# AdaLN grouped-query causal attention block followed by top-two mixture of experts

A Trainium2 kernel in raw Bass, and a series of changes to it. Each change is traced through the code, then its result is given.

The kernel normalises and modulates two batches of 1024 tokens, runs causal attention with 16 query heads over 4 key groups, then a gated mixture of 8 experts. Each operand of `product` is split into a high and a low part, and `product` accumulates three matmuls in PSUM. Per batch the keys and values pass through the two halves of `raw`: Vector writes a half, ACT cuts its high part, and another subtraction cuts its low part. Pool cuts the query and output weights of each head, and SP then streams the next head into the single buffers `wq_raw` and `wo_raw`. All ordering between the queues comes from counting semaphores such as `kv_raw`, `kv_hi`, `k_cut`, `wq_cut` and `moe_mm`.

## The inputs

The reference program's inputs, by name, type and shape:

~~~text
L0_attn_x: float32 [2, 1024, 256]
L0_attn_wq: float32 [256, 2048]
L0_attn_bq: float32 [2048]
L0_attn_wkv: float32 [256, 1024]
L0_attn_bkv: float32 [1024]
L0_attn_wo: float32 [2048, 256]
L0_ffn_gate_w: float32 [8, 256]
L0_ffn_expert_w: float32 [8, 256, 256]
L0_ffn_expert_b: float32 [8, 256]
L0_c: float32 [2, 256]
L0_wmod: float32 [256, 1536]
~~~

## The kernel

This version passes the check below. Parts that the changes do not touch are left out, as marked.

~~~python
from contextlib import ExitStack
import numpy as np
import concourse.bass as bass
from concourse import mybir
F32 = mybir.dt.float32
F32R = mybir.dt.float32r
BF16 = mybir.dt.bfloat16
U32 = mybir.dt.uint32
ALU = mybir.AluOpType
ACT = mybir.ActivationFunctionType
AXIS_X = mybir.AxisListType.X
P = 128
B, T, E = 2, 1024, 256
G, QPG, D = 4, 4, 128
HEADS = G * QPG
KE = E // P
NT = T // P
CH = 512
NC = T // CH
TPC = CH // P
EXPERTS, O = 8, 256
EPS = 1e-5
SCALE = float(1.0 / np.sqrt(np.float32(D)))
MASKED = -3.0e38
FREE = 2
MIX = [0, 2, 1, 3, 4, 5, 6, 7]
BANK_READ = [max(MIX.index(2 * i), MIX.index(2 * i + 1)) + 1 for i in range(EXPERTS // 2)]
SA, CA, GA, SB, CB, GB = range(6)
STEPS = [(c, j) for c in range(NC) for j in range((c + 1) * TPC)]
NS = len(STEPS)
PT = 3
LAG = 2
LAST_STEP = [max(q for q in range(NS) if STEPS[q][0] == c) for c in range(NC)]
SECOND_HIDDEN = [0, 2, 4, 6]
FIRST_KEYS = 3
FIRST_TURN = 2
PIECES = []
# ... lines 38 to 45 left out
FIRST_PIECE = [next(q for q in range(NS) if PIECES[q][0] == i) for i in range(NT)]
def score_offset(i):
    w = (i + 1) * P
    return CH - PIECES[FIRST_PIECE[i]][2] if w > CH else 0
def prob_offset(i):
    return P * i * (i + 1) // 2
PROBS = prob_offset(NT)
# ... lines 53 to 62 left out
def adaln_block(nc, x, wq, bq, wkv, bkv, wo, gate_w, expert_w, expert_b, c_in, wmod, out):
    ctx = ExitStack()
    with ctx:
        def sem(name):
            return ctx.enter_context(nc.semaphore(name))
        top = [-(-nc.sbuf_base // 64) * 64]
        def at(name, shape, dt, offset):
            return nc.alloc_sbuf_tensor_at(name, shape, dt, offset=offset)
        def sb(name, shape, dt=F32):
            size = int(np.prod(shape[1:])) * (2 if dt == BF16 else 4)
            offset = top[0]
            top[0] = -(-(offset + size) // 32) * 32
            assert top[0] <= nc.sbuf_usable_end, (name, top[0], nc.sbuf_usable_end)
            return at(name, shape, dt, offset)
        def here():
            return top[0]
# ... lines 79 to 81 left out
        kv_at = here()
        k_hi = sb("k_hi", [P, G, T], F32R)
        k_lo = sb("k_lo", [P, G, T], F32R)
        v_hi = sb("v_hi", [P, NT, G, D], F32R)
        v_lo = sb("v_lo", [P, NT, G, D], F32R)
# ... lines 87 to 150 left out
        def moe(name, shape, dt=F32):
            offset = moe_top[0]
            moe_top[0] += -(-int(np.prod(shape[1:])) * 4 // 32) * 32
            assert moe_top[0] <= p_at + 8 * PROBS
            return at(name, shape, dt, offset)
# ... lines 156 to 181 left out
        ps_s = ctx.enter_context(nc.psum_tensor("ps_s", [P, 2, T], F32))
        ps_t = ctx.enter_context(nc.psum_tensor("ps_t", [P, 2, CH], F32))
        ps_o = ctx.enter_context(nc.psum_tensor("ps_o", [P, CH], F32))
        ps_m = ctx.enter_context(nc.psum_tensor("ps_m", [P, CH], F32))
        def kv_bank(u):
            return ps_s[:, (u % 4) // 2, (u % 2) * CH:(u % 2 + 1) * CH]
        def raw_of(u):
            return raw[:, (u if u < G * NC else u + 1) % 2, :]
        x_in = [sem(f"x_in{i}") for i in range(NC + B - 1)]
# ... lines 191 to 200 left out
        wkv_hi_set, wkv_lo_set = sem("wkv_hi_set"), sem("wkv_lo_set")
        kv_mm, kv_raw, kv_hi, k_cut, v_cut = sem("kv_mm"), sem("kv_raw"), sem("kv_hi"), sem("k_cut"), sem("v_cut")
        shift_set = sem("shift_set")
        acc_zero = sem("acc_zero")
# ... lines 205 to 239 left out
        def _(sp):
            sp.dma_start(c_rows[:, :], c_in).then_inc(c_in_set, 16)
            for c in range(NC):
                tiles = slice(c * TPC, (c + 1) * TPC)
                sp.dma_start(xs[:, tiles, :], x_tiles[:, tiles, :]).then_inc(x_in[c], 16)
            sp.dma_start(wkv_raw[:, :, :, :, :].rearrange("p k g two d -> p k (g two d)"), wkv_v).then_inc(wkv_in, 16)
# ... lines 246 to 248 left out
            for b in range(1, B):
                tiles = slice(b * NT, (b + 1) * NT)
                sp.dma_start(xs[:, tiles, :], x_tiles[:, tiles, :]).then_inc(x_in[NC + b - 1], 16)
            def load_head(n, r, g):
                if not (isinstance(n, int) and n == 0):
                    sp.wait_ge(wq_cut, n)
                sp.dma_start(wq_raw[:, :, :], wq_h[:, :, bass.ds(r + g * QPG, 1), :]
                             .rearrange("p k h d -> p k (h d)")).then_inc(wq_in, 16)
                if not (isinstance(n, int) and n == 0):
                    sp.wait_ge(wo_cut, n)
                sp.dma_start(wo_raw[:, :], wo_h[:, bass.ds(r + g * QPG, 1), :]
                             .rearrange("d h e -> d (h e)")).then_inc(wo_in, 16)
# ... lines 261 to 281 left out
            def store(n, par):
                sp.wait_ge(yout_set, n + 1)
                sp.dma_start(out_tiles[:, bass.ds(n, 1), :].rearrange("p n e -> p (n e)"),
                             y_out[:, par, :]).then_inc(out_done[par], 16)
# ... lines 286 to 295 left out
        def _(pool):
# ... lines 297 to 300 left out
            pool.affine_select(out=ident[:, :], in_=ident[:, :], compare_op=ALU.not_equal, fill=1.0, base=0,
                               pattern=[[-1, P]], channel_multiplier=1).then_inc(const_set, 1)
            pool.affine_select(out=ident_bf[:, :], in_=ident_bf[:, :], compare_op=ALU.not_equal, fill=1.0, base=0,
                               pattern=[[-1, P]], channel_multiplier=1).then_inc(const_set, 1)
            pool.affine_select(out=mask_bf[:, :], in_=mask_bf[:, :], compare_op=ALU.is_ge, fill=MASKED, base=0,
                               pattern=[[-1, P]], channel_multiplier=1).then_inc(const_set, 1)
            pool.memset(ones_row[:, :], 1.0).then_inc(const_set, 1)
            pool.memset(neg_half[:, :], -0.5).then_inc(const_set, 1)
            pool.iota(iota8[:, :], pattern=[[1, EXPERTS]], base=0, channel_multiplier=0,
                      allow_small_or_imprecise_dtypes=True).then_inc(const_set, 1)
            for z in (pz_hi, pz_lo):
                pool.memset(z[:, :].bitcast(F32), 0.0).then_inc(const_set, 1)
            pool.wait_ge(const_set, 5)
            def inverse_deviations(lo, hi, count):
                pool.wait_ge(var_set, count)
                pool.tensor_tensor(rstd[:, lo:hi], var_eps[:, lo:hi], neg_half[:, lo:hi],
                                   ALU.pow).then_inc(rstd_set, 1)
            for c in range(NC):
                inverse_deviations(c * TPC, (c + 1) * TPC, c + 1)
            def cut_wkv(b):
                for i, (hi, lo) in enumerate(((wk_hi, wk_lo), (wv_hi, wv_lo))):
                    for k in range(KE):
                        pool.wait_ge(wkv_hi_set, 4 * b + 2 * i + k + 1)
                        pool.tensor_tensor(lo[:, k, :, :], wkv_raw[:, k, :, i, :], hi[:, k, :, :].bitcast(F32),
                                           ALU.subtract).then_inc(wkv_lo_set, 1)
            def clear_sums(b):
                pool.wait_ge(ht_mm[b], NC * KE)
                pool.memset(acc[:, b * NT:(b + 1) * NT, :], 0.0).then_inc(acc_zero, 1)
            def values_lo(b):
                for j in range(NT):
                    pool.wait_ge(kv_hi, 16 * b + G * NC + j + 1)
                    pool.tensor_tensor(v_lo[:, j, :, :].rearrange("p g d -> p (g d)"), raw_of(G * NC + j),
                                       v_hi[:, j, :, :].rearrange("p g d -> p (g d)").bitcast(F32),
                                       ALU.subtract).then_inc(v_cut, 1)
            def second_hidden_lo():
                for u in range(NC * KE):
                    c, k = divmod(u, KE)
                    part = slice(T + c * CH, T + (c + 1) * CH)
                    pool.wait_ge(ht_hi[1], u + 1)
                    pool.tensor_tensor(h_lo[:, k, part], h1_raw[:, u % 2, :], h_hi[:, k, part].bitcast(F32),
                                       ALU.subtract).then_inc(ht_lo[1], 1)
            def cut_wq(n, par):
                pool.wait_ge(wq_in, (n + 1) * 16)
                if not (isinstance(n, int) and n < 2):
                    pool.wait_ge(q_mm, n * NC - 2)
                pool.sem_inc(seen_pool, 1)
                pool.tensor_scalar(wq_hi[par][:, :, :], wq_raw[:, :, :], 1.0, 1.0, ALU.mult, ALU.mult).then_inc(w_step, 1)
                pool.wait_ge(w_step, n * 2 + 1)
                pool.tensor_tensor(wq_lo[par][:, :, :], wq_raw[:, :, :], wq_hi[par][:, :, :].bitcast(F32),
                                   ALU.subtract).then_inc(wq_cut, 1)
            def cut_wo(n, par):
                pool.wait_ge(wo_in, (n + 1) * 16)
                if not (isinstance(n, int) and n < 2):
                    pool.wait_ge(y_mm, n * 4 - 4)
                pool.sem_inc(seen_pool, 1)
                pool.tensor_scalar(wo_hi[par][:, :], wo_raw[:, :], 1.0, 1.0, ALU.mult, ALU.mult).then_inc(w_step, 1)
                pool.wait_ge(w_step, n * 2 + 2)
                pool.tensor_tensor(wo_lo[par][:, :], wo_raw[:, :], wo_hi[par][:, :].bitcast(F32),
                                   ALU.subtract).then_inc(wo_cut, 1)
            for b in range(B):
                cut_wkv(b)
                cut_wq(b * HEADS, 0)
                cut_wo(b * HEADS, 0)
                cut_wq(b * HEADS + 1, 1)
                if b == 0:
                    pool.wait_ge(xn_set, NT)
                    inverse_deviations(0, NT, NC + 1)
                values_lo(b)
                clear_sums(b)
                cut_wo(b * HEADS + 1, 1)
                if b == 0:
                    second_hidden_lo()
                for g in range(2, G):
                    cut_wq(b * HEADS + g, g % 2)
                    cut_wo(b * HEADS + g, g % 2)
                with pool.Fori(1, QPG) as r:
                    for g in range(G):
                        cut_wq(r * G + (b * HEADS + g), g % 2)
                        cut_wo(r * G + (b * HEADS + g), g % 2)
            def row(n):
                return acc[:, bass.ds(n, 1), :].rearrange("p n e -> p (n e)")
            def residual(n, b):
                pool.tensor_tensor(row(n), row(n), gmod[:, b, 0, :], ALU.mult).then_inc(xga_set, 1)
                pool.wait_ge(xga_set, n + 1)
                pool.sem_inc(seen_pool, 1)
                pool.tensor_tensor(row(n), row(n), x_again[:, bass.ds(n, 1), :].rearrange("p n e -> p (n e)"),
                                   ALU.add).then_inc(x1_set, 1)
            def inverse_deviation(n, par):
                pool.wait_ge(ve2_set, n + 1)
                pool.tensor_tensor(rs2[:, par, :], ve2[:, par, :], neg_half[:, 0:1], ALU.pow).then_inc(rs2_set, 1)
            def hidden_lo(n, par):
                pool.wait_ge(h2_hi_set, n + 1)
                pool.tensor_tensor(h2_lo[par][:, :, :], h2[:, par, :, :], h2_hi[par][:, :, :].bitcast(F32),
                                   ALU.subtract).then_inc(h2_lo_set, 1)
            def finish(n, b, par, use):
                pool.wait_ge(out_done[par], use * 16 + 16)
                pool.wait_ge(mixed, (n + 2) * EXPERTS)
# ... lines 398 to 438 left out
        def _(pe):
            def product(out_ap, a, b, start, stop):
                nc.tensor.matmul(out_ap, a[1], b[0], start=start, stop=False)
                nc.tensor.matmul(out_ap, a[0], b[1], start=False, stop=False)
                return nc.tensor.matmul(out_ap, a[0], b[0], start=False, stop=stop)
# ... lines 444 to 460 left out
            def turn_normalised(u):
                c, k = divmod(u, KE)
                pe.wait_ge(xn_set, TPC * (c + 1))
                if u >= 2:
# ... lines 465 to 469 left out
            def turn_second(u):
                c, k = divmod(u, KE)
                pe.wait_ge(xn1_set, TPC * (c + 1))
                if u == 1:
# ... lines 474 to 491 left out
            def queries(n, par, b, c):
                pe.wait_ge(wq_cut, n + 1)
                tokens = slice(b * T + c * CH, b * T + (c + 1) * CH)
                for k in range(KE):
                    last = product(ps_m[:, :], (wq_hi[par][:, k, :], wq_lo[par][:, k, :]),
                                   (h_hi[:, k, tokens], h_lo[:, k, tokens]), k == 0, k == KE - 1)
                last.then_inc(q_mm, 1)
            def score_piece(n, par, g, q, first):
# ... lines 500 to 502 left out
                if q == FIRST_PIECE[i] and not (first and i < 2):
                    pe.wait_ge(exp_set, n * NT + (i - 1))
                rows = slice(i * P, (i + 1) * P)
                col = score_offset(i) + c0
                keys = slice(c0, c0 + w)
                last = product(ps_s[:, i % 2, col:col + w], (q_hi[par][:, rows], q_lo[par][:, rows]),
                               (k_hi[:, g, keys], k_lo[:, g, keys]), True, not ends)
                if ends:
                    diag = score_offset(i) + i * P
# ... lines 512 to 539 left out
            def project(n, par, c, pair):
                if pair == 0:
                    pe.wait_ge(o_lo_set, n * NC + (c + 1))
                    if c == 0:
                        pe.wait_ge(wo_cut, n + 1)
                for i in range(2):
                    rows = slice((2 * pair + i) * P, (2 * pair + i + 1) * P)
                    last = product(ps_m[:, i * E:(i + 1) * E], (o_hi[c][:, rows], o_lo[c][:, rows]),
                                   (wo_hi[par][:, :], wo_lo[par][:, :]), True, True)
                last.then_inc(y_mm, 1)
            def turn_weights(u):
                e2, k = divmod(u, KE)
                if u == 0:
                    pe.wait_ge(we_in, 16)
# ... lines 554 to 562 left out
            def modulation_rows(b, bank):
                pe.wait_ge(silu_b_set, 1)
                pe.wait_ge(gmod_in, 48)
                for m in range(2):
                    for k in range(KE):
                        last = pe.matmul(bank[:, m * E:(m + 1) * E], silu_b[:, k, b, :],
                                         gmod_w[:, k, m, :], start=k == 0, stop=k == KE - 1)
                last.then_inc(gmod_mm, 1)
            def turn_hidden(n, par, bank=None):
                if bank is None:
                    bank = ps_t[:, par, :]
                pe.wait_ge(xn2_set, n + 1)
                for k in range(KE):
                    last = pe.transpose(bank[:, k * P:(k + 1) * P], xn2[:, par, k * P:(k + 1) * P], ident[:, :])
                last.then_inc(h2_t, 1)
            def gate(n, par, bank=ps_o):
                pe.wait_ge(h2_set, n * KE + KE)
                if not (isinstance(n, int) and n < 2):
                    pe.wait_ge(logits_set, n)
                for k in range(KE):
                    last = pe.matmul(bank[:, 0:EXPERTS], h2[:, par, k, :], gate_t[:, k, :],
                                     start=k == 0, stop=k == KE - 1)
                last.then_inc(gate_mm, 1)
            def frame(n, l, b):
# ... lines 587 to 591 left out
                for q in range(NS):
# ... lines 593 to 617 left out
                    if first and q in SECOND_HIDDEN:
                        turn_second(SECOND_HIDDEN.index(q))
                    if b == 0 and l + 1 == HEADS and FIRST_KEYS <= q < FIRST_KEYS + G * NC:
                        keys(1, q - FIRST_KEYS)
                    if q == 7:
                        if prev:
# ... lines 624 to 645 left out
            def keys(b, u):
                c, g = divmod(u, G)
                if u == 0:
                    pe.wait_ge(wkv_lo_set, 4 * b + 2)
# ... lines 650 to 653 left out
                if u >= 4:
                    pe.wait_ge(kv_raw, 16 * b + u - 3)
                tokens = slice(b * T + c * CH, b * T + (c + 1) * CH)
                for k in range(KE):
                    last = product(kv_bank(u), (wk_hi[:, k, g, :], wk_lo[:, k, g, :]),
# ... lines 659 to 675 left out
            for b in range(B):
# ... lines 677 to 700 left out
                queries(n0, 0, b, 1)
                pe.wait_ge(k_cut, G * NC * (b + 1))
                for q in range(NS):
                    score_piece(n0, 0, 0, q, b == 0)
# ... lines 705 to 717 left out
            def turn_coef(n, par):
                pe.wait_ge(coef_set, n + 1)
                pe.wait_ge(yb_set, n + 1)
                pe.transpose(ps_m[0:EXPERTS, 0:P], coef[:, par, :], ident[:, :]).then_inc(coef_mm, 1)
            def mix_bias(n, par):
                pe.wait_ge(coef_t_set, n + 1)
                pe.matmul(ps_m[:, 0:O], coef_t[:, par, :], ebias[:, :], start=True, stop=True).then_inc(yb_mm, 1)
            def experts(n, par, e2):
                if e2 == 0:
                    pe.wait_ge(h2_lo_set, n + 1)
                pe.wait_ge(mixed, n * EXPERTS + BANK_READ[e2])
                for k in range(KE):
                    w = [t[:, k, 2 * e2:2 * e2 + 2, :].rearrange("p x o -> p (x o)") for t in (we_hi, we_lo)]
                    last = product(kv_bank(e2), (h2_hi[par][:, k, :], h2_lo[par][:, k, :]), w, k == 0, k == KE - 1)
                last.then_inc(moe_mm, 1)
            def slot(n, par, more):
                experts(n, par, 0)
                turn_coef(n, par)
                if more:
                    turn_hidden(n + 1, 1 - par)
                experts(n, par, 1)
                mix_bias(n, par)
                if more:
                    gate(n + 1, 1 - par)
                experts(n, par, 2)
                experts(n, par, 3)
            pe.sem_inc(moe_mm, FREE * EXPERTS // 2)
            n = B * HEADS - 1
            for q in range(NS - LAG, NS):
                weigh_values(n, G - 1, q, False)
            pe.wait_ge(we_lo_set, EXPERTS // 2 * KE)
            pe.wait_ge(logits_set, 1)
            experts(0, 0, 0)
            pe.wait_ge(y_add, n * 4 + 2)
            project(n, 1, 1, 0)
            experts(0, 0, 1)
            pe.wait_ge(y_add, n * 4 + 3)
            project(n, 1, 1, 1)
            turn_hidden(1, 1)
            pe.wait_ge(y_add, n * 4 + 4)
            turn_coef(0, 0)
            gate(1, 1)
            mix_bias(0, 0)
            experts(0, 0, 2)
            experts(0, 0, 3)
            with pe.Fori(0, B * NT // 4 - 1) as it:
                for i in range(4):
                    slot(it * 4 + (i + 1), (i + 1) % 2, True)
            for n in range(B * NT - 3, B * NT):
                slot(n, n % 2, n + 1 < B * NT)
        @block.scalar
        def _(act):
            def keep_hi(dst, src, scale=1.0):
                return nc.scalar.activation(dst, src, ACT.Copy, scale=scale)
            act.dma_start(wmod_sb[:, :, 0:2 * E].rearrange("p k (m e) -> p k m e", e=E),
                          wmod_v[:, :, SA:CA + 1, :]).then_inc(wmod_in[0], 16)
            act.wait_ge(rows_used, 1)
            nc.scalar.activation(sig_tmp[:, 0, :], silu_c[:, :, :].rearrange("p k b -> p (k b)"), ACT.Exp,
                                 scale=-1.0).then_inc(sig_exp, 1)
            act.dma_start(bias_rows[0:HEADS, :], bq.rearrange("(h d) -> h d", d=D)).then_inc(small_in, 16)
            act.dma_start(bias_rows[HEADS:HEADS + G, :], bkv_v[0, :, :]).then_inc(small_in, 16)
            act.dma_start(vb_row[0:1, :].rearrange("o (g d) -> o g d", d=D), bkv_v[1:2, :, :]).then_inc(small_in, 16)
            act.dma_start(gate_rows[:, :], gate_w).then_inc(small_in, 16)
            def cut_weights(b, i):
                act.wait_ge(wkv_in, 16 * (b + 1))
                for k in range(KE):
                    keep_hi((wk_hi, wv_hi)[i][:, k, :, :], wkv_raw[:, k, :, i, :]).then_inc(wkv_hi_set, 1)
            def hidden(b, u):
                c, k = divmod(u, KE)
                src = ps_t[:, u % 2, :] if b == 0 else (ps_m if u else ps_o)[:, :]
                mid = (raw, h1_raw)[b][:, u % 2, :]
                act.wait_ge(ht_mm[b], u + 1)
# ... lines 790 to 795 left out
            def normalise_second(first_tile):
                act.wait_ge(shift_set, 1)
                for i in range(first_tile, first_tile + 2):
                    row = xs[:, NT + i, :]
                    nc.scalar.activation(row, row, ACT.Identity, scale=rstd[:, i:i + 1],
                                         bias=var_eps[:, i:i + 1]).then_inc(xn1_set, 1)
# ... lines 802 to 806 left out
            def exponentials(n, par, i):
                w = (i + 1) * P
                act.wait_ge(max_set, n * NT + (i + 1))
                col = score_offset(i)
                nc.scalar.activation(probs[par][:, prob_offset(i):prob_offset(i) + w], ps_s[:, i % 2, col:col + w],
                                     ACT.Exp, bias=neg_max[:, par, i:i + 1],
                                     accum_out=sums[:, par, i:i + 1]).then_inc(exp_set, 1)
            def probs_hi(n, q, first):
                c, j = STEPS[q]
                act.wait_ge(t_mm, n * NS + (q + 1))
                if not (first and q < PT):
                    act.wait_ge(pv_mm, n * NS + (q - PT + 1))
                lo = (max(j, c * TPC) - c * TPC) * P
                dst = pz_hi[:, P:2 * P] if q in LAST_STEP else pt_hi[:, q % PT, lo:CH]
                keep_hi(dst, ps_t[:, q % 2, lo:CH]).then_inc(pt_hi_set, 1)
            def output_hi(n, c, first):
                act.wait_ge(pv_mm, n * NS + (LAST_STEP[c] + 1))
                if not first:
                    act.wait_ge(y_mm, n * 4 + (2 * c - 2))
                keep_hi(o_hi[c][:, :], ps_o[:, :]).then_inc(o_hi_set, 1)
            def queries_hi(n, par, c):
                act.wait_ge(q_raw, n * NC + (c + 1))
                keep_hi(q_hi[par][:, c * CH:(c + 1) * CH], raw[:, c, :], SCALE).then_inc(q_hi_set, 1)
            def frame(n, l, b):
# ... lines 831 to 833 left out
                for q in range(NS):
# ... lines 835 to 858 left out
                    if b + 1 < B and l + 1 == HEADS:
                        if q == 0:
                            act.wait_ge(t_mm, n * NS)
                        if q < 2:
                            cut_weights(1, q)
                        if FIRST_KEYS <= q < FIRST_KEYS + G * NC:
                            upper(1, q - FIRST_KEYS)
            def upper(b, u):
                act.wait_ge(kv_raw, 16 * b + u + 1)
                if u < G * NC:
                    c, g = divmod(u, G)
                    dst = k_hi[:, g, c * CH:(c + 1) * CH]
                else:
                    dst = v_hi[:, u - G * NC, :, :].rearrange("p g d -> p (g d)")
                keep_hi(dst, raw_of(u)).then_inc(kv_hi, 1)
            def hidden2(n, b, par, bank=None):
                if bank is None:
# ... lines 876 to 883 left out
            def gate(n, par, bank=ps_o):
                act.wait_ge(gate_mm, n + 1)
                nc.scalar.activation(logits[:, par, :], bank[:, 0:EXPERTS], ACT.Copy).then_inc(logits_set, 1)
                act.wait_ge(gap_set, n + 1)
                nc.scalar.activation(egap[:, par, :], gap[:, par, :], ACT.Exp).then_inc(egap_set, 1)
            def turned_coef(n, par):
                act.wait_ge(coef_mm, n + 1)
                nc.scalar.activation(coef_t[:, par, :], ps_m[0:EXPERTS, 0:P], ACT.Copy).then_inc(coef_t_set, 1)
            def mix_bias(n, par):
                act.wait_ge(yb_mm, n + 1)
                nc.scalar.activation(y_bias[:, par, :], ps_m[:, 0:O], ACT.Copy).then_inc(yb_set, 1)
            def weights_hi(u):
                e2, k = divmod(u, KE)
                act.wait_ge(we_t, u + 1)
                keep_hi(we_hi[:, k, 2 * e2:2 * e2 + 2, :].rearrange("p x o -> p (x o)"),
                        kv_bank(2 + u % 2)).then_inc(we_hi_set, 1)
# ... lines 900 to 945 left out
        def _(dve):
# ... lines 947 to 955 left out
            def row_stats(b, lo, hi):
                for i in range(lo, hi):
                    nc.vector.bn_stats(stats[:, i, :], xs[:, b * NT + i, :]).then_inc(ln_step, 1)
            def deviations(b, lo, hi):
                for i in range(lo, hi):
                    dve.wait_ge(ln_step, b * NT + i + 1)
                    nc.vector.bn_aggr(mv[:, i, :], stats[:, i, :]).then_inc(agg_step, 1)
                dve.wait_ge(agg_step, b * NT + hi)
                nc.vector.tensor_scalar(var_eps[:, lo:hi], mv[:, lo:hi, 1], EPS, None, ALU.add).then_inc(var_set, 1)
            def modulation_columns(pair):
                dve.wait_ge(modt_mm, pair + 1)
                for i in range(2):
                    cols = slice(i * KE * B, (i + 1) * KE * B)
                    last = nc.vector.tensor_scalar(modt[:, 2 * pair + i, :, :].rearrange("p k b -> p (k b)"),
                                                   (kv_bank(2), ps_m)[pair][:, cols], float(i), None, ALU.add)
                last.then_inc(modt_set, 1)
# ... lines 972 to 975 left out
            for c in range(NC):
                dve.wait_ge(rstd_set, c + 1)
                for i in range(c * TPC, (c + 1) * TPC):
                    nc.vector.tensor_scalar(xs[:, i, :], xs[:, i, :], mv[:, i, 0:1], rstd[:, i:i + 1],
                                            ALU.subtract, ALU.mult).then_inc(xn_set, 1)
                if c == 0:
                    modulation_columns(0)
            for u in range(NC * KE):
                c, k = divmod(u, KE)
                part = slice(c * CH, (c + 1) * CH)
                dve.wait_ge(ht_hi[0], u + 1)
                nc.vector.tensor_tensor(h_lo[:, k, part], raw[:, u % 2, :], h_hi[:, k, part].bitcast(F32),
                                        ALU.subtract).then_inc(ht_lo[0], 1)
                if u == KE:
                    dve.wait_ge(x_in[NC], 16)
# ... lines 991 to 1000 left out
            def kv_raw_part(b, u):
                if 2 <= u < G * NC:
                    dve.wait_ge(k_cut, G * NC * b + u - 1)
                elif u == G * NC:
                    dve.wait_ge(k_cut, G * NC * (b + 1))
                elif u == G * NC + 1:
                    dve.wait_ge(q_lo_set, b * HEADS * NC + 1)
                elif u == G * NC + 2:
                    dve.wait_ge(q_lo_set, b * HEADS * NC + 2)
                elif u > G * NC + 2:
                    dve.wait_ge(v_cut, NT * b + u - G * NC - 1)
                elif b == 0:
                    dve.wait_ge(ht_lo[0], NC * KE)
                else:
                    dve.wait_ge(q_lo_set, b * HEADS * NC)
                dve.wait_ge(kv_mm, 16 * b + u + 1)
                if u < G * NC:
                    c, g = divmod(u, G)
                    last = nc.vector.scalar_tensor_tensor(raw_of(u), kv_bank(u),
                                                          qk_bias[:, HEADS + g:HEADS + g + 1],
                                                          pos[:, c * CH:(c + 1) * CH], ALU.add, ALU.add)
                else:
                    last = nc.vector.tensor_tensor(raw_of(u), ps_t[:, u % 2, :], v_bias[:, :], ALU.add)
                last.then_inc(kv_raw, 1)
            def second_shift():
                dve.wait_ge(rstd_set, NC + 1)
                nc.vector.scalar_tensor_tensor(var_eps[:, :], mv[:, :, 0], -1.0, rstd[:, :], ALU.mult,
                                               ALU.mult).then_inc(shift_set, 1)
            def keys_lo(b, u):
                c, g = divmod(u, G)
                part = slice(c * CH, (c + 1) * CH)
                dve.wait_ge(kv_hi, 16 * b + u + 1)
                nc.vector.tensor_tensor(k_lo[:, g, part], raw_of(u), k_hi[:, g, part].bitcast(F32),
                                        ALU.subtract).then_inc(k_cut, 1)
            def maxima(n, par, i):
                w = (i + 1) * P
                dve.wait_ge(s_mm, n * NT + (i + 1))
                col = score_offset(i)
                nc.vector.tensor_reduce(neg_max[:, par, i:i + 1], ps_s[:, i % 2, col:col + w], AXIS_X, ALU.max,
                                        negate=True).then_inc(max_set, 1)
            def probs_lo(n, q):
                c, j = STEPS[q]
                dve.wait_ge(pt_hi_set, n * NS + (q + 1))
                lo = (max(j, c * TPC) - c * TPC) * P
                hi_t, lo_t = [(z[:, P:2 * P] if q in LAST_STEP else t[:, q % PT, lo:CH])
                              for z, t in ((pz_hi, pt_hi), (pz_lo, pt_lo))]
                nc.vector.tensor_tensor(lo_t, ps_t[:, q % 2, lo:CH], hi_t.bitcast(F32),
                                        ALU.subtract).then_inc(pt_lo_set, 1)
            def output_lo(n, c):
                dve.wait_ge(o_hi_set, n * NC + (c + 1))
                nc.vector.tensor_tensor(o_lo[c][:, :], ps_o[:, :], o_hi[c][:, :].bitcast(F32),
                                        ALU.subtract).then_inc(o_lo_set, 1)
            def queries_raw(n, g, b, c, r, after=None):
                head = r + g * QPG
                bias = qk_bias[:, head:head + 1] if isinstance(head, int) else qk_bias[:, bass.ds(head, 1)]
                if after:
                    dve.wait_ge(*after)
                else:
                    dve.wait_ge(q_lo_set, n * NC + (c - 1))
                dve.wait_ge(q_mm, n * NC + (c + 1))
                nc.vector.scalar_tensor_tensor(raw[:, c, :], ps_m[:, :], bias, pos[:, c * CH:(c + 1) * CH],
                                               ALU.add, ALU.add).then_inc(q_raw, 1)
            def queries_lo(n, par, c):
                part = slice(c * CH, (c + 1) * CH)
                dve.wait_ge(q_hi_set, n * NC + (c + 1))
                nc.vector.scalar_tensor_tensor(q_lo[par][:, part], raw[:, c, :], SCALE,
                                               q_hi[par][:, part].bitcast(F32), ALU.mult,
                                               ALU.subtract).then_inc(q_lo_set, 1)
            def sum_inverse(n, par, c):
                part = slice(c * TPC, (c + 1) * TPC)
                dve.wait_ge(exp_set, n * NT + (c + 1) * TPC)
                nc.vector.reciprocal(rsum[:, par, part], sums[:, par, part]).then_inc(rsum_set, 1)
            def add_projection(n, par, b, c, pair):
                dve.wait_ge(y_mm, n * 4 + (2 * c + pair + 1))
# ... lines 1075 to 1082 left out
            def frame(n, l, b, r):
                par, g = l % 2, l % G
                prev, nxt, nxt2 = l > 0, l + 1 < HEADS, l + 2 < HEADS
                for q in range(NS):
# ... lines 1087 to 1090 left out
                    probs_lo(n, q)
                    if q == LAST_STEP[0] + LAG:
                        output_lo(n, 0)
                    if q == 10 and nxt2:
                        queries_raw(n + 2, (l + 2) % G, b, 0, r(2))
                    if q != 1 and nxt and PIECES[q][3]:
                        maxima(n + 1, 1 - par, PIECES[q][0])
                    if q == 11 and nxt2:
                        queries_lo(n + 2, par, 0)
                    if q == 2:
                        sum_inverse(n, par, 0)
                    if q == 6:
                        sum_inverse(n, par, 1)
                    if q == 0 and nxt:
                        queries_raw(n + 1, (l + 1) % G, b, 1, r(1))
                    if q == 2 and nxt:
                        queries_lo(n + 1, 1 - par, 1)
                    if q == 3 and prev:
                        add_projection(n - 1, 1 - par, b, 1, 0)
                    if q == 6 and prev:
                        add_projection(n - 1, 1 - par, b, 1, 1)
                    if q == 7:
                        add_projection(n, par, b, 0, 0)
                    if q == 8:
                        add_projection(n, par, b, 0, 1)
                    if b + 1 < B and l + 1 == HEADS:
                        if FIRST_KEYS <= q < FIRST_KEYS + G * NC:
                            kv_raw_part(1, q - FIRST_KEYS)
                        if FIRST_KEYS < q < FIRST_KEYS + G * NC + 1:
                            keys_lo(1, q - FIRST_KEYS - 1)
                    if b + 1 == B and l + 2 == HEADS:
                        if q == 1:
                            repeat_silu()
                        if q == 10:
                            modulation_part(0, 0)
                            modulation_part(0, 1)
                        if q == 11:
                            modulation_part(0, 2)
                            modulation_part(0, 3)
                    if b + 1 == B and l + 1 == HEADS:
                        if 1 <= q < 5:
                            modulation_part(1, q - 1)
                        if FIRST_TURN <= q < FIRST_TURN + EXPERTS // 2 * KE:
                            weights_lo(q - FIRST_TURN)
                        if 6 <= q < 8:
                            statistics(q - 6, q - 6)
                        if 8 <= q < 10:
                            normalise(q - 8, q - 8)
                        if q == 10:
                            statistics(2, 0)
            def repeat_silu():
                for k in range(KE):
                    for b in range(B):
                        last = nc.vector.tensor_scalar(silu_b[:, k, b, :], ident[:, :], 0.0, silu_c[:, k, b:b + 1],
                                                       ALU.mult, ALU.add)
                last.then_inc(silu_b_set, 1)
            def weights_lo(u):
                e2, k = divmod(u, KE)
                dve.wait_ge(we_hi_set, u + 1)
                hi, lo = [t[:, k, 2 * e2:2 * e2 + 2, :].rearrange("p x o -> p (x o)") for t in (we_hi, we_lo)]
                nc.vector.tensor_tensor(lo, kv_bank(2 + u % 2), hi.bitcast(F32), ALU.subtract).then_inc(we_lo_set, 1)
            def modulation_part(b, i):
                g = (ps_m[:, :], kv_bank(0))[b]
# ... lines 1154 to 1166 left out
                    nc.vector.scalar_tensor_tensor(gmod[:, b, :, :].rearrange("p m e -> p (m e)"), sign, -1.0, size,
                                                   ALU.add, ALU.mult).then_inc(gmod_set, 1)
            def row(n):
                return acc[:, bass.ds(n, 1), :].rearrange("p n e -> p (n e)")
            def statistics(n, par):
                if not (isinstance(n, int) and n < 2):
                    dve.wait_ge(xn2_set, n - 1)
                dve.wait_ge(x1_set, n + 1)
                nc.vector.bn_stats(st2[:, par, :], row(n)).then_inc(ln_step, 1)
                dve.wait_ge(ln_step, n * 2 + (B * NT + 1))
                dve.sem_inc(seen, 1)
                nc.vector.bn_aggr(mv2[:, par, :], st2[:, par, :]).then_inc(ln_step, 1)
                dve.wait_ge(ln_step, n * 2 + (B * NT + 2))
                nc.vector.tensor_scalar(ve2[:, par, :], mv2[:, par, 1:2], EPS, None, ALU.add).then_inc(ve2_set, 1)
            def normalise(n, par):
                if not (isinstance(n, int) and n < 2):
                    dve.wait_ge(h2_t, n - 1)
                dve.wait_ge(rs2_set, n + 1)
                nc.vector.tensor_scalar(xn2[:, par, :], row(n), mv2[:, par, 0:1], rs2[:, par, :],
                                        ALU.subtract, ALU.mult).then_inc(xn2_set, 1)
            for b in range(B):
                n0 = b * HEADS
                nk = G * NC
                if b == 0:
                    dve.wait_ge(pos_in, 16)
                    dve.wait_ge(vb_set, 1)
                    for u in range(nk):
                        kv_raw_part(0, u)
                        if u >= 1:
                            keys_lo(0, u - 1)
                        if u == G * NC // 2:
                            modulation_columns(1)
                            second_shift()
                    keys_lo(0, nk - 1)
                else:
                    output_lo(n0 - 1, 1)
                queries_raw(n0, 0, b, 0, 0, after=(k_cut, nk * (b + 1)))
                kv_raw_part(b, nk)
                if b > 0:
                    add_projection(n0 - 1, 1, b - 1, 1, 0)
                queries_lo(n0, 0, 0)
                if b > 0:
                    add_projection(n0 - 1, 1, b - 1, 1, 1)
                kv_raw_part(b, nk + 1)
                queries_raw(n0, 0, b, 1, 0, after=(v_cut, NT * b + 1))
                queries_lo(n0, 0, 1)
                for i in range(NT):
                    maxima(n0, 0, i)
                    if i + 2 < NT:
                        kv_raw_part(b, nk + i + 2)
                    elif i + 2 == NT:
                        queries_raw(n0 + 1, 1, b, 0, 0, after=(v_cut, NT * (b + 1)))
                queries_lo(n0 + 1, 1, 0)
                dve.wait_ge(acc_zero, b + 1)
                frame(n0, 0, b, lambda d: d // G)
                with dve.Fori(0, (HEADS - 4) // G) as it:
                    for s in range(G):
                        frame(it * G + (n0 + 1 + s), 1 + s, b, lambda d, s=s, it=it: it + (1 + s + d) // G)
                for l in range(HEADS - 3, HEADS):
                    frame(n0 + l, l, b, lambda d, l=l: (l + d) // G)
            def choose(n, par):
                dve.wait_ge(logits_set, n + 1)
# ... lines 1229 to 1231 left out
                nc.vector.tensor_scalar(gap[:, par, :], top_v[:, par, 1:2], top_v[:, par, 0:1], None,
                                        ALU.subtract).then_inc(gap_set, 1)
                nc.vector.max_index(top_i[:, par, :], top_v[:, par, :], logits[:, par, :]).then_inc(gate_step, 1)
                dve.wait_ge(gate_step, n * 7 + 2)
# ... lines 1236 to 1292 left out
_INS = ['L0_attn_x', 'L0_attn_wq', 'L0_attn_bq', 'L0_attn_wkv', 'L0_attn_bkv', 'L0_attn_wo', 'L0_ffn_gate_w',
        'L0_ffn_expert_w', 'L0_ffn_expert_b', 'L0_c', 'L0_wmod']
_OUTS = [((B, T, E), 'float32')]
def kernel(**inputs):
# ... lines 1297 to 1302 left out
    for name in _INS:
        a = _np.ascontiguousarray(inputs[name])
        arrays[f"in_{name}_dram"] = a
        args.append(nc.dram_tensor(f"in_{name}_dram", a.shape, _mybir.dt.from_np(a.dtype), kind="ExternalInput").ap())
    for i, (shape, dtype) in enumerate(_OUTS):
        dt = _mybir.dt.from_np(_np.dtype(dtype))
        args.append(nc.dram_tensor(f"out_{i}_dram", shape, dt, kind="ExternalOutput").ap())
# ... lines 1310 to 1313 left out
~~~

## The check

Each version is built for the chip and then run in the instruction-level simulator with its race detector on. The run must end, and the outputs must be finite and agree with the reference within bounds. A version can fail by a data race (a PSUM bank conflict among them), a semaphore race, a deadlock, NaN or inf, wrong values, a read of memory that it has not written, or a refusal by the build. The simulator fills memory that was never written with NaN and refuses most reads of bytes that still belong to an earlier tile.

## Change 1, to the kernel above

~~~diff
--- before.py
+++ after.py
@@ -326,6 +326,13 @@
             def clear_sums(b):
                 pool.wait_ge(ht_mm[b], NC * KE)
                 pool.memset(acc[:, b * NT:(b + 1) * NT, :], 0.0).then_inc(acc_zero, 1)
+            def keys_lo(b):
+                for u in range(G * NC):
+                    c, g = divmod(u, G)
+                    part = slice(c * CH, (c + 1) * CH)
+                    pool.wait_ge(kv_hi, 16 * b + u + 1)
+                    pool.tensor_tensor(k_lo[:, g, part], raw_of(u), k_hi[:, g, part].bitcast(F32),
+                                       ALU.subtract).then_inc(k_cut, 1)
             def values_lo(b):
                 for j in range(NT):
                     pool.wait_ge(kv_hi, 16 * b + G * NC + j + 1)
@@ -360,11 +367,12 @@
             for b in range(B):
                 cut_wkv(b)
                 cut_wq(b * HEADS, 0)
-                cut_wo(b * HEADS, 0)
-                cut_wq(b * HEADS + 1, 1)
                 if b == 0:
                     pool.wait_ge(xn_set, NT)
                     inverse_deviations(0, NT, NC + 1)
+                keys_lo(b)
+                cut_wo(b * HEADS, 0)
+                cut_wq(b * HEADS + 1, 1)
                 values_lo(b)
                 clear_sums(b)
                 cut_wo(b * HEADS + 1, 1)
@@ -754,11 +762,11 @@
             pe.wait_ge(y_add, n * 4 + 3)
             project(n, 1, 1, 1)
             turn_hidden(1, 1)
+            experts(0, 0, 2)
             pe.wait_ge(y_add, n * 4 + 4)
             turn_coef(0, 0)
             gate(1, 1)
             mix_bias(0, 0)
-            experts(0, 0, 2)
             experts(0, 0, 3)
             with pe.Fori(0, B * NT // 4 - 1) as it:
                 for i in range(4):
@@ -1116,8 +1124,6 @@
                     if b + 1 < B and l + 1 == HEADS:
                         if FIRST_KEYS <= q < FIRST_KEYS + G * NC:
                             kv_raw_part(1, q - FIRST_KEYS)
-                        if FIRST_KEYS < q < FIRST_KEYS + G * NC + 1:
-                            keys_lo(1, q - FIRST_KEYS - 1)
                     if b + 1 == B and l + 2 == HEADS:
                         if q == 1:
                             repeat_silu()
@@ -1192,12 +1198,9 @@
                     dve.wait_ge(vb_set, 1)
                     for u in range(nk):
                         kv_raw_part(0, u)
-                        if u >= 1:
-                            keys_lo(0, u - 1)
                         if u == G * NC // 2:
                             modulation_columns(1)
                             second_shift()
-                    keys_lo(0, nk - 1)
                 else:
                     output_lo(n0 - 1, 1)
                 queries_raw(n0, 0, b, 0, 0, after=(k_cut, nk * (b + 1)))
~~~

The change moves the `keys_lo` subtractions from the Vector queue to the Pool queue, ahead of `cut_wo(b * HEADS, 0)`, and issues `experts(0, 0, 2)` before the last `y_add` wait. Two things are to be checked: whether every wait on Pool's path through `keys_lo(b)` can be met without a later `k_cut` increment, and whether `kv_raw_part` rewrites a `raw` half only after both its readers finish.

In batch 0 Pool issues `inverse_deviations(0, NT, NC + 1)` before `keys_lo(b)`. Vector's key loop stops at u = 4 in `second_shift()`, which waits for `rstd_set` of 3, and that increment stands ahead of the key work. Part u on Pool waits for `kv_hi` of 16b+u+1, given by `upper` after `kv_raw`. For u from 2 to 7 `kv_raw_part(b, u)` asks for `k_cut` of no more than 8b+u-1, which is parts up to u-2. In batch 1 Pool first passes `cut_wkv(1)` and `cut_wq(16, 0)`: ACT gives their `wkv_hi_set` at q = 0 and 1 of the last frame, ahead of `upper(1, 0)`, and the `q_mm` of 30 is reached in an earlier frame. Part u therefore needs no later part, and each batch adds 8.

Half `u % 2` is read by `upper` and by Pool's subtraction of the same part. The subtraction waits for `kv_hi`, so its completed `k_cut` covers both readers before part u+2 rewrites the half. At u = 8, and in the first `queries_raw`, Vector waits for all 8(b+1).

`experts(0, 0, 2)` is still the third pair issued, so `moe_mm` keeps its order. It writes `kv_bank(2)`, whose weight readers finished under `pe.wait_ge(we_lo_set, EXPERTS // 2 * KE)`. The `y_add` wait still precedes `turn_coef`, which writes `ps_m`.

Verdict: it passes the check.

Result: the version passed the check.

## Change 2, to the kernel above

~~~diff
--- before.py
+++ after.py
@@ -1197,7 +1197,6 @@
                         if u == G * NC // 2:
                             modulation_columns(1)
                             second_shift()
-                    keys_lo(0, nk - 1)
                 else:
                     output_lo(n0 - 1, 1)
                 queries_raw(n0, 0, b, 0, 0, after=(k_cut, nk * (b + 1)))
~~~

The change removes the call `keys_lo(0, nk - 1)` that follows the first batch's key loop on the Vector queue. Two things are to be checked: whether `k_cut` still reaches the `nk * (b + 1)` that `queries_raw` and the other waiters require, and whether every part of `k_lo` that `score_piece` reads in the first batch has been written.

Only `keys_lo` on Vector increments `k_cut`, once per call. In the first-batch loop `nk` is 8 and the call stands under `if u >= 1`, so it cuts parts 0 to 6: seven increments. Vector's next step, `queries_raw(n0, 0, b, 0, 0, after=(k_cut, nk * (b + 1)))`, waits for 8. The remaining calls, `keys_lo(1, q - FIRST_KEYS - 1)`, stand behind that wait on the same queue.

The eighth increment thus needs Vector to pass a wait for eight. `q_raw` stays at 0, which parks `queries_hi` on ACT. `kv_raw_part(b, nk)` is also behind the wait, so `kv_raw` stops at 8 and `upper` cannot raise `kv_hi` to 9. Pool's `values_lo(0)` waits for that 9 and never reaches `cut_wo(b * HEADS + 1, 1)`. `wo_cut` stays at 1, and SP's load of the next `wo_raw` waits for 2.

Part 7 is c = 1, g = 3, so `k_lo[:, 3, 512:1024]` is never written. PE itself waits for `k_cut` of 8 before its `score_piece` loop, so the deadlock comes before that read.

Verdict: it deadlocks.

Result: the version deadlocked.

~~~text
DeadlockException: Deadlock detected!
simulate(): machine quiescent with 26 timeline(s) still parked — deadlock:
  core 0 I-1233: parked on SemWait { wait: SyncWait { sync_type: semaphore, id: 150, ant_name: Some("q_raw"), wait_mode: sem_ge_imm, wait_value: Some(1), wait_reg: None }, receive_overhead_ns: 12 }
  core 0 I-168: parked on SemWait { wait: SyncWait { sync_type: semaphore, id: 147, ant_name: Some("wo_cut"), wait_mode: sem_ge_imm, wait_value: Some(2), wait_reg: None }, receive_overhead_ns: 0 }
  core 0 I-425: parked on SemWait { wait: SyncWait { sync_type: semaphore, id: 139, ant_name: Some("kv_hi"), wait_mode: sem_ge_imm, wait_value: Some(9), wait_reg: None }, receive_overhead_ns: 35 }
[cut]
~~~

## Change 3, on top of change 1

This one passes the check and is taken as given; later changes start from it.

~~~diff
--- before.py
+++ after.py
@@ -1034,12 +1034,6 @@
                 dve.wait_ge(rstd_set, NC + 1)
                 nc.vector.scalar_tensor_tensor(var_eps[:, :], mv[:, :, 0], -1.0, rstd[:, :], ALU.mult,
                                                ALU.mult).then_inc(shift_set, 1)
-            def keys_lo(b, u):
-                c, g = divmod(u, G)
-                part = slice(c * CH, (c + 1) * CH)
-                dve.wait_ge(kv_hi, 16 * b + u + 1)
-                nc.vector.tensor_tensor(k_lo[:, g, part], raw_of(u), k_hi[:, g, part].bitcast(F32),
-                                        ALU.subtract).then_inc(k_cut, 1)
             def maxima(n, par, i):
                 w = (i + 1) * P
                 dve.wait_ge(s_mm, n * NT + (i + 1))
~~~

## Change 4, on top of change 3

~~~diff
--- before.py
+++ after.py
@@ -367,13 +367,15 @@
             for b in range(B):
                 cut_wkv(b)
                 cut_wq(b * HEADS, 0)
+                cut_wo(b * HEADS, 0)
+                cut_wq(b * HEADS + 1, 1)
                 if b == 0:
                     pool.wait_ge(xn_set, NT)
                     inverse_deviations(0, NT, NC + 1)
                 keys_lo(b)
-                cut_wo(b * HEADS, 0)
                 cut_wq(b * HEADS + 1, 1)
                 values_lo(b)
+                cut_wo(b * HEADS, 0)
                 clear_sums(b)
                 cut_wo(b * HEADS + 1, 1)
                 if b == 0:
@@ -767,6 +769,7 @@
             turn_coef(0, 0)
             gate(1, 1)
             mix_bias(0, 0)
+            experts(0, 0, 2)
             experts(0, 0, 3)
             with pe.Fori(0, B * NT // 4 - 1) as it:
                 for i in range(4):
~~~

The change adds Pool calls of `cut_wo(b * HEADS, 0)` and `cut_wq(b * HEADS + 1, 1)` before `keys_lo(b)`, moves the existing `cut_wo` after `values_lo(b)`, and adds an `experts(0, 0, 2)` call after `mix_bias(0, 0)`. Two things are to be checked: whether `w_step`, `wq_cut` and `wo_cut` counts still match the head each waiter means, and whether `moe_mm` counts still match the expert pair each reader expects.

`cut_wq(b * HEADS + 1, 1)` now runs twice with n = 1 in batch 0. The first call waits for `wq_in` of 32, cuts head 1 and raises `wq_cut` to 2. SP's `load_head` guards head n with `sp.wait_ge(wq_cut, n)`, so 2 releases head 2's DMA into the single `wq_raw`, taking `wq_in` to 48. The `wo_cut` of 1 that SP needs before it came from the first `cut_wo(b * HEADS, 0)`.

The second call follows `keys_lo(b)`. It waits for `(n + 1) * 16` = 32 again, already true, and n < 2 skips the `q_mm` wait. Its `tensor_scalar` reads `wq_raw` into `wq_hi[1]` while nothing orders it against head 2's transfer; only 48 would show that the data had landed. This is a data race. `w_step` is also already 3, so `pool.wait_ge(w_step, n * 2 + 1)` no longer covers the call's own first half.

`moe_mm` has a second fault: the repeated `experts(0, 0, 2)` rewrites `kv_bank(2)` and makes pair 3 the fifth `experts` increment instead of the fourth. That lies after the last head, so the `wq_raw` race is met first.

Verdict: it fails with a data race.

Result: the version failed with a data race.

~~~text
RaceCondition: Single-core race (core 0)
READ(wq_raw_71) without proper synchronization with prior op WRITE(wq_raw_71) that updates wq_in to 48, but this READ only waited on wq_in >= 32. The prior op is SDMA packets on HWDGE queue of SP (qSPDynamicHW) engines 0,1,2,3,4,5,6,7,8,9,10,11,12,13,14,15 (#11 on engine 0).
Prior Instruction I-166 :  SP DMACopy wait:S[wq_cut]>=2 out=[dt.float32@wq_raw_71_set:[[256, 128], [128, 2], [1, 128]]] in=[dt.float32@in_L0_attn_wq_dram_set+1024:[[2048, 128], [262144, 2], [1, 128]]] queue=qSPDynamicHW mode=Copy oob_is_err=True cce_op=AluOpType.bypass single_packet=False ant_dge_precooked=True  update:S[wq_in]+=16
[cut]
~~~
